# A change to a kernel

A Trainium2 kernel in raw Bass. Each change is traced through the code before it is run; then its result is given, and at the end why.

## The inputs

From the reference program:

~~~python
kernel_name = 'mk_flamingo_gated_d1_seqx_r4_68bb3c'
~~~

The reference program's inputs, by name, type and shape:

~~~text
x: float32 [16, 112, 512]
ctx_512: float32 [16, 375, 128]
g_xattn: float32 [1]
g_ffn: float32 [1]
L0_xattn_Wq: float32 [2048, 512]
L0_xattn_w_kc_q: float32 [16, 128, 384]
L0_xattn_w_kc_kv: float32 [16, 128, 128]
L0_xattn_W_qr: float32 [16, 384, 64]
L0_xattn_W_kr: float32 [16, 128, 64]
L0_xattn_Wo: float32 [512, 2048]
L0_ffn_gate_w: float32 [64, 512]
L0_ffn_gu_w: float32 [64, 256, 512]
L0_ffn_dp_w: float32 [64, 512, 128]
L0_ffn_sh_gate_w: float32 [128, 512]
L0_ffn_sh_up_w: float32 [128, 512]
L0_ffn_sh_down_w: float32 [512, 128]
L0_ffn_sh_gate1_w: float32 [1, 512]
~~~

## The kernel

This version passes the check below. Parts that the changes do not touch are left out, as marked.

~~~python
from contextlib import ExitStack
import numpy as np
import concourse.bass as bass
from concourse import mybir
F32 = mybir.dt.float32
F32R = mybir.dt.float32r
I32 = mybir.dt.int32
U32 = mybir.dt.uint32
ALU = mybir.AluOpType
ACT = mybir.ActivationFunctionType
AX_X = mybir.AxisListType.X
B, S, C = 16, 112, 512
L, D = 375, 128
H, K, Q, R = 16, 128, 384, 64
E, I, TOP = 64, 128, 8
EPS = 1e-5
P = 128
CJ = C // P
QJ = Q // P
LJ, LP = 3, L // 3
GB = 4
NG = B // GB
GT = GB * S
ROWS = H * S
RT = ROWS // P
TR = 96
MT = 3
CAP = TR * MT
# ... lines 29 to 37 left out
def shape_constants():
    sq, cq = rope_tables(S, Q)
    sk, ck = rope_tables(L, D)
    half = Q // 2
# ... lines 42 to 59 left out
class Queue:
    def __init__(self, counts):
        self.ops, self.counts, self.passed = [], counts, {}
    def wait(self, *marks):
        for mark in marks:
            if mark is None:
                continue
            sem, value = mark
            if self.passed.get(id(sem), 0) < value:
                self.passed[id(sem)] = value
                self.ops.append(lambda eng, s=sem, v=value: eng.wait_ge(s, v))
    def do(self, fn, sem=None, by=1):
        if sem is None:
            self.ops.append(lambda eng: fn(eng))
            return None
        self.counts[id(sem)] = self.counts.get(id(sem), 0) + by
        self.ops.append(lambda eng: fn(eng).then_inc(sem, by))
        return sem, self.counts[id(sem)]
# ... lines 78 to 80 left out
def build(nc, a, out):
    with ExitStack() as ctx:
        def sb(name, shape, dt=F32):
            return ctx.enter_context(nc.sbuf_tensor(name, shape, dt))
        def sem(name):
            return ctx.enter_context(nc.semaphore(name))
        counts = {}
        pe, dve, act, pool, sp = (Queue(counts) for _ in range(5))
# ... lines 89 to 94 stand in the diff
        sin_q = sb("sin_q", [P, QJ, S])
        cos_k = sb("cos_k", [LP, LJ, D])
        sin_k = sb("sin_k", [LP, LJ, D])
        ident = sb("ident", [P, P])
        before = sb("before", [S, S])
# ... lines 100 to 102 left out
        minus_half = sb("minus_half", [P, 1])
        gates = sb("gates", [P, 2])
        tanh_g = sb("tanh_g", [P, 2])
# ... lines 106 to 112 left out
                  (shared_out, a["shared_out"])]
        for dst, src in consts:
            const_loaded = sp.do(lambda e, d=dst, s=src: e.dma_start(d[:], s), s_const, 16)
        for n, g in enumerate((a["g_xattn"], a["g_ffn"])):
# ... lines 117 to 122 stand in the diff
            table_clear = sp.do(lambda e, d=dst, s=src: e.dma_start(d, s), s_zero, 16)
# ... lines 124 to 215 stand in the diff
        rank_sb = sb("rank_sb", [S, E])
        scratch_e = sb("scratch_e", [S, E])
        top = sb("top", [S, TOP])
        top_i = sb("top_i", [S, TOP], U32)
        pair = sb("pair", [S, 8, TOP])
        weight = [sb(f"weight{i}", [S, TOP]) for i in range(2)]
        pos_i = [sb(f"pos_i{i}", [S, TOP], I32) for i in range(2)]
        entry = [sb(f"entry{i}", [S, TOP, 2], I32) for i in range(2)]
        small = sb("small", [S, 8])
# ... lines 225 to 233 stand in the diff
        s_xt = sem("s_xt")
        s_xt_ev = sem("s_xt_ev")
        s_qp = sem("s_qp")
        s_qp_ev = sem("s_qp_ev")
# ... lines 238 to 255 stand in the diff
        s_sh = sem("s_sh")
        s_sh_a = sem("s_sh_a")
# ... lines 258 to 282 stand in the diff
            xt_mm[b] = t
            act.wait(t, q_proj_over)
# ... lines 285 to 304 stand in the diff
                n = g * H + h
                pe.wait(w_loaded[n], bank_read[0], *[xt_ready[g * GB + i] for i in range(GB)])
                for j in range(CJ):
                    m = pe.do(lambda e, j=j: e.matmul(bank[0][:, 0:GT], wq[n % NW][:, j, :],
                                                      xn_t[:, j, :, :].rearrange("p b s -> p (b s)"),
                                                      start=(j == 0), stop=(j == CJ - 1)), s_qp)
                act.wait(m, ql_done.get(h - 2))
# ... lines 312 to 314 left out
            def latent(h):
                n = g * H + h
                for j in range(QJ):
                    pe.wait(hk_ready[h], bank_read[1 + j])
                    m = pe.do(lambda e, j=j: e.matmul(bank[1 + j][:, 0:GT], wcq[n % NW][:, j * P:(j + 1) * P],
                                                      q_hk[h % 2][:], start=True, stop=True), s_ql)
                    dve.wait(m, qd_done.get(h - 2))
                    src = bank[1 + j][:, 0:GT].rearrange("p (b s) -> p b s", b=GB)
# ... lines 323 to 328 left out
            def to_context(h):
                n = g * H + h
                pe.wait(rope_done[h], bank_read[4])
                for j in range(2 * QJ):
                    src = (q_cos if j < QJ else q_sin)[h % 2][:, j % QJ, :]
                    m = pe.do(lambda e, j=j, src=src: e.matmul(bank[4][:, 0:GT], m_w[n % NW][:, j, :], src,
# ... lines 335 to 344 stand in the diff
                    last = project(h)
                if 1 <= h <= H:
# ... lines 347 to 452 stand in the diff
                m = pe.do(lambda e, j=j: e.transpose(bank[7][:, j * S:(j + 1) * S], xn2[:, j * P:(j + 1) * P],
                                                     ident[0:S, 0:S]), s_xt)
            xn2_turned[0] = m
            act.wait(m, xn2t_used[0])
            xn2t_ready[0] = bank_read[7] = act.do(
                lambda e: e.activation(xn2_t[:], bank[7][:, 0:CJ * S].rearrange("p (j s) -> p j s", j=CJ), ACT.Copy),
                s_xt_ev)
        def router_and_shared_in(b):
            pe.wait(xn2t_ready[0], bank_read[6])
            parts = [(bank[6][0:S, 0:E + 1], lambda j: xn2_t[:, j, :], lambda j: router_w[:, j, :]),
                     (bank[6][:, 128:128 + S], lambda j: shared_in[:, j, 0:I], lambda j: xn2_t[:, j, :]),
                     (bank[6][:, 256:256 + S], lambda j: shared_in[:, j, I:2 * I], lambda j: xn2_t[:, j, :])]
            for o, lhs, rhs in parts:
                for j in range(CJ):
                    m = pe.do(lambda e, o=o, w=lhs(j), x=rhs(j), j=j: e.matmul(o, w, x, start=(j == 0), stop=(j == CJ - 1)),
                              s_sh)
            xn2t_used[0] = m
            gate, up = bank[6][:, 128:128 + S], bank[6][:, 256:256 + S]
            act.wait(m, base_done[0])
            act.do(lambda e: e.activation(sh_t[:], gate, ACT.Tanh, scale=0.5), s_sh_a)
            th = act.do(lambda e: e.activation(small[:, 0:1], bank[6][0:S, E:E + 1], ACT.Tanh, scale=0.5), s_sh_a)
            dve.wait(th, route_done[0])
            dve.do(lambda e: e.tensor_copy(logit[:], bank[6][0:S, 0:E + 1]), s_route)
            v = dve.do(lambda e: e.scalar_tensor_tensor(sh_v[:], sh_t[:], 1.0, gate, ALU.add, ALU.mult), s_route)
            dve.wait(v)
            sh_ready[0] = bank_read[6] = dve.do(
                lambda e: e.scalar_tensor_tensor(sh_w[:], sh_v[:], 0.5, up, ALU.mult, ALU.mult), s_route)
# ... lines 480 to 495 stand in the diff
            return mark
        def choose(b):
            lg = logit[:, 0:E]
            dve.wait((s_route, counts[id(s_route)]))
# ... lines 500 to 504 left out
            if mask_used[0] is not None:
                dve.wait(mask_used[0])
            mk = chain(lambda e: e.tensor_tensor(mask[:], left[:], lg, ALU.not_equal))
            dve.do(lambda e: e.tensor_copy(pair[:, 0, :], top_i[:]), s_route)
            mx = chain(lambda e: e.tensor_scalar(small[:, 3:4], top[:, 0:1], -1.0, None, ALU.mult))
            act.wait(mx)
            ex = act.do(lambda e: e.activation(pair[:, 1, :], top[:], ACT.Exp, bias=small[:, 3:4],
                                               accum_out=small[:, 4:5]), s_sh_a)
            pe.wait(mk, bank_read[7])
            pe.do(lambda e: e.matmul(bank[7][0:S, 0:E], before[:], mask[:], start=True, stop=False), s_sh)
            rank = pe.do(lambda e: e.matmul(bank[7][0:S, 0:E], ones[:, 0:S], count[:], start=False, stop=True), s_sh)
            dve.wait(ex)
# ... lines 517 to 519 left out
            act.wait(rank, rank_used[0])
            bank_read[7] = act.do(lambda e: e.activation(rank_sb[:], bank[7][0:S, 0:E], ACT.Copy), s_sh_a)
            return bank_read[7]
        mask_used, rank_used = [None], [None]
        def place(b, rank):
            dve.wait(rank)
            for k in range(TOP):
                if k:
                    dve.wait(last)
                last = dve.do(lambda e, k=k: e.scalar_tensor_tensor(
                    scratch_e[:], expert[:], pair[:, 0, k:k + 1], rank_sb[:], ALU.is_equal, ALU.mult,
                    accum_out=pair[:, 2, k:k + 1]), s_route)
            rank_used[0] = last
            dve.wait(last)
            mask_used[0] = dve.do(lambda e: e.tensor_tensor(count[:], count[:], mask[:], ALU.add), s_route)
            ex, r, m, q, t, f, g1 = (pair[:, n, :] for n in (0, 2, 3, 4, 5, 6, 7))
# ... lines 536 to 545 left out
            dve.wait(scattered[b % 2])
            dve.do(lambda e: e.tensor_copy(entry[b % 2][:, :, 0], token[:, b:b + 1].to_broadcast([S, TOP])), s_route)
            chain(lambda e: e.tensor_copy(entry[b % 2][:, :, 1].bitcast(F32), weight[b % 2][:]))
            ready = route_done[0] = dve.do(lambda e: e.scalar_tensor_tensor(
                pos_i[b % 2][:], m, float(NT), t, ALU.mult, ALU.add), s_route)
            dve.wait(ready)
            pool.wait(ready, table_clear)
            for k in range(TOP):
# ... lines 554 to 602 stand in the diff
        NE = 3
        w_gu = [sb(f"w_gu{i}", [P, CJ, 2 * I]) for i in range(NE)]
        w_dp = [sb(f"w_dp{i}", [I, C]) for i in range(NE)]
        w_gu_s = [[sb(f"w_gu_s{i}{p}", [P, CJ, 2 * I], F32R) for p in "hl"] for i in range(2)]
        w_dp_s = [[sb(f"w_dp_s{i}{p}", [I, C], F32R) for p in "hl"] for i in range(3)]
# ... lines 608 to 610 left out
        xg_t = [[sb(f"xg_t{i}{p}", [P, CJ, CAP], F32R) for p in "hl"] for i in range(2)]
# ... lines 612 to 614 left out
        e_inner_s = [[sb(f"e_inner_s{i}{p}", [I, CAP], F32R) for p in "hl"] for i in range(2)]
# ... lines 616 to 626 left out
        s_gu = sem("s_gu")
        s_tanh_e = sem("s_tanh_e")
        s_inner = sem("s_inner")
        s_down = sem("s_down")
# ... lines 631 to 634 left out
        for queue in (pe, dve, act, pool, sp):
            queue.wait(*attention_over)
        totals = pe.do(lambda e: e.matmul(bank[7][0:S, 0:E], ones[:, 0:S], count[:], start=True, stop=True), s_et)
        dve.wait(totals)
        for fn in (lambda e: e.tensor_reduce(total[:, 0:1], bank[7][0:S, 0:E], AX_X, ALU.max),
# ... lines 640 to 642 left out
                   lambda e: e.tensor_copy(rounds[:], total[0:1, 3:4])):
            rounds_ready = dve.do(fn, s_rounds)
            dve.wait(rounds_ready)
        bank_read[7] = rounds_ready
# ... lines 647 to 658 stand in the diff
                ew_loaded[x] = sp.do(lambda e, d=dst, s=src: e.dma_start(d, s), s_ew[x % NE], 16)
        def split_expert(x):
            for full, (high, low), used in ((w_gu[x % NE], w_gu_s[x % 2], gu_done.get(x - 2)),
                                            (w_dp[x % NE], w_dp_s[x % 3], down_done.get(x - 3))):
# ... lines 663 to 666 left out
        def gather(x):
            pool.wait(index_loaded, turned.get(x - NXG // MT))
            for i in range(MT):
                n = x * MT + i
                gathered[n] = pool.do(lambda e, n=n: e.indirect_dma_start(
                    x_g[n % NXG][:], None, xn2_dram, bass.IndirectOffsetOnAxis(ap=index[:, n, 0:1], axis=0)),
                    s_xg[n % NXG], 16)
        def turn(x):
            high, low = xg_t[x % 2]
            for i in range(MT):
                n = x * MT + i
                bk = n % 3
                pe.wait(gathered[n], bank_read[bk])
# ... lines 680 to 683 left out
                src = bank[bk][:, 0:CJ * TR].rearrange("p (j t) -> p j t", j=CJ)
                act.wait(m, gu_done.get(x - 2))
# ... lines 686 to 689 left out
        def inner(x):
            g, u = 3, 4
            pe.wait(ew_split[x], xt_low[x], bank_read[g], bank_read[u])
# ... lines 693 to 699 stand in the diff
            act.wait(m, inner_done.get(x - 2))
            t = act.do(lambda e: e.activation(e_tanh[i][:], bank[g][:, 0:CAP], ACT.Tanh, scale=0.5), s_tanh_e)
            dve.wait(t, down_done.get(x - 2))
# ... lines 703 to 708 left out
            dve.wait(dve.do(lambda e: e.tensor_copy(high[:], e_inner[i][:]), s_inner))
            inner_done[x] = dve.do(lambda e: e.tensor_tensor(low[:], e_inner[i][:], high[:], ALU.subtract), s_inner)
        def down(x):
            for i in range(MT):
                n = x * MT + i
# ... lines 714 to 720 stand in the diff
                    dve.wait(m, added.get(n - NY), index_loaded)
                    r = dve.do(lambda e, n=n, bk=bk, w=w: e.tensor_scalar(y_sb[n % NY][:], bank[bk][0:TR, :], w, None,
                                                                          ALU.mult), s_y_v)
                else:
                    act.wait(m, added.get(n - NY), index_loaded)
# ... lines 726 to 728 left out
        def add(x):
# ... lines 730 to 736 left out
        for x in range(3):
            load_expert(x)
            gather(x)
# ... lines 740 to 745 stand in the diff
            if x < E:
                inner(x)
# ... lines 748 to 756 stand in the diff
        s_loop_gather = sem("s_loop_gather_dma")
        s_loop_add = sem("s_loop_add_dma")
        l_index = sb("l_index", [TR, 2], I32)
# ... lines 760 to 779 left out
        def loop_pool(eng, r, x):
# ... lines 781 to 783 left out
            eng.wait_ge(s_loop_gather, (r * E + x + 1) * 16)
            eng.nop().then_inc(lp["gather"], 1)
            take(eng, "y")
            eng.indirect_dma_start(out, bass.IndirectOffsetOnAxis(ap=l_index[:, 0:1], axis=0), y_sb[0][:], None,
                                   compute_op=ALU.add).then_inc(s_loop_add, 16)
            eng.wait_ge(s_loop_add, (r * E + x + 1) * 16)
# ... lines 790 to 812 left out
        def loop_dve(eng, r, x):
            take(eng, "tanh")
            eng.scalar_tensor_tensor(e_half[0][:, 0:TR], e_tanh[0][:, 0:TR], 1.0, bank[2][:, 0:TR], ALU.add,
                                     ALU.mult).then_inc(lp["half"], 1)
            take(eng, "half")
            eng.scalar_tensor_tensor(e_inner[0][:, 0:TR], e_half[0][:, 0:TR], 0.5, bank[3][:, 0:TR], ALU.mult,
                                     ALU.mult).then_inc(lp["inner"], 1)
        for queue, body in ((sp, loop_sp), (pool, loop_pool), (pe, loop_pe), (act, loop_act), (dve, loop_dve)):
            queue.wait(rounds_ready, *adds_over)
# ... lines 822 to 861 left out
~~~

## The check

Each version is built for the chip and then run in the instruction-level simulator with its race detector on. The run must end, and the outputs must be finite and agree with the reference within bounds. A version can fail by a data race, a semaphore race, a deadlock, NaN or inf, wrong values, a read of memory that it has not written, or a refusal by the build. The simulator fills memory that was never written with NaN and refuses most reads of bytes that still belong to an earlier tile. The race detector takes semaphore waits and drains, with what follows from them, as order. Queue order serves between TensorE's matmuls and transposes, except in the row-tile case below; on another engine it does not order a compute instruction's write after an earlier compute instruction's read, whatever the distance. It also counts as data races, when nothing orders them, two engines on one PSUM bank and 32-partition quadrant, reads included; two matmuls from different row tiles of one tiling mode into one bank and quadrant; and two Pool instructions in which different Q7 cores both read or both write the same 16 partitions, the cores being counted from each operand's start partition. A wait on an engine's compute instruction covers its earlier compute instructions. Most reads of SBUF or PSUM bytes last written under another tensor's name are refused, padding included.

## Change 1, to the kernel above

~~~diff
--- before.py
+++ after.py
@@ -89,6 +89,7 @@
         bank = [ctx.enter_context(nc.psum_tensor(f"bank{i}", [P, 512], F32)) for i in range(8)]
         bank_read = [None] * 8
         m_dram = nc.dram_tensor("m_dram", [H, P, 2 * QJ * D], F32).ap()
+        v_dram = nc.dram_tensor("v_dram", [H, D, C], F32).ap()
         xn2_dram = nc.dram_tensor("xn2_dram", [B * S + CAP, C], F32).ap()
         table = nc.dram_tensor("table", [TR * NT, 2], I32).ap()
         cos_q = sb("cos_q", [P, QJ, S])
@@ -117,6 +118,8 @@
             const_loaded = sp.do(lambda e, n=n, g=g: e.dma_start(gates[:, n:n + 1], g.partition_broadcast(P)),
                                  s_const, 16)
         s_zero = sem("s_zero")
+        s_pad = sem("s_pad")
+        dve.wait(const_loaded)
         table_3d = table.rearrange("(r t) w -> r t w", r=TR)
         for dst, src in ((table_3d, a["c_table"]), (xn2_dram[B * S:, :], a["c_pad_rows"]),
                          (out[B * S:, :], a["c_pad_rows"])):
@@ -124,92 +127,89 @@
         s_tanh = sem("s_tanh")
         act.wait(const_loaded)
         tanh_done = act.do(lambda e: e.activation(tanh_g[:], gates[:], ACT.Tanh), s_tanh)
-        v_w = sb("v_w", [D, H, C])
-        s_fold_ld = sem("s_fold_ld")
-        s_fold = sem("s_fold")
-        s_fold_ev = sem("s_fold_ev")
-        s_m_st = sem("s_m_st")
-        s_v_ld = [sem(f"s_v_ld{i}") for i in range(2)]
-        s_v = sem("s_v")
-        s_v_ev = sem("s_v_ev")
-        with ExitStack() as fold:
-            def fsb(name, shape, dt=F32):
-                return fold.enter_context(nc.sbuf_tensor(name, shape, dt))
-            wqr = fsb("wqr", [R, H, Q])
-            wqr_roll = fsb("wqr_roll", [R, H, Q])
-            wkr = fsb("wkr", [R, H, D])
-            wkv = fsb("wkv", [K, H, D])
-            m_sb = fsb("m_sb", [P, 4, 2 * QJ * D])
-            wo = fsb("wo", [K, 2, C])
+        def fold_weights():
+            s_fold_qr = sem("s_fold_qr")
+            s_fold_kv = sem("s_fold_kv")
+            s_fold = sem("s_fold")
+            s_fold_v = sem("s_fold_v")
+            s_fold_a = sem("s_fold_a")
+            s_m_st = [sem(f"s_m_st{i}") for i in range(2)]
+            s_v_ld = [sem(f"s_v_ld{i}") for i in range(2)]
+            s_v_st = [sem(f"s_v_st{i}") for i in range(2)]
+            for dst, src in ((wqr[:], a["w_qr"]), (wkr[:], a["w_kr"])):
+                qr_loaded = act.do(lambda e, d=dst, s=src: e.dma_start(d, s), s_fold_qr, 16)
+            kv_loaded = act.do(lambda e: e.dma_start(wkv[:], a["w_kv"]), s_fold_kv, 16)
             half = Q // 2
-            for dst, src in ((wqr[:], a["w_qr"]), (wkr[:], a["w_kr"]),
-                             (wqr_roll[:, :, 0:half], a["w_qr"][:, :, half:Q]),
-                             (wqr_roll[:, :, half:Q], a["w_qr"][:, :, 0:half]), (wkv[:], a["w_kv"])):
-                fold_loaded = act.do(lambda e, d=dst, s=src: e.dma_start(d, s), s_fold_ld, 16)
-            pe.wait(fold_loaded)
-            m_stored = []
-            s_m_slot = [sem(f"s_m_slot{i}") for i in range(4)]
+            pieces = [(j, 0, j * P, P) for j in range(QJ)]
+            for j in range(QJ):
+                at, done = (j * P + half) % Q, 0
+                while done < P:
+                    n = min(P - done, Q - at)
+                    pieces.append((QJ + j, done, at, n))
+                    at, done = (at + n) % Q, done + n
+            pe.wait(qr_loaded)
             for h in range(H):
                 b0 = 2 * (h % 4)
                 pe.wait(bank_read[b0], bank_read[b0 + 1])
-                for j in range(2 * QJ):
-                    src = (wqr if j < QJ else wqr_roll)[:, h, (j % QJ) * P:(j % QJ + 1) * P]
-                    m_ready = pe.do(lambda e, o=bank[b0 + j // 3][:, (j % 3) * D:(j % 3 + 1) * D], w=src, h=h:
+                for j, row, at, n in pieces:
+                    m_ready = pe.do(lambda e, o=bank[b0 + j // QJ][row:row + n, (j % QJ) * D:(j % QJ + 1) * D],
+                                    w=wqr[:, h, at:at + n], h=h:
                                     e.matmul(o, w, wkr[:, h, :], start=True, stop=True), s_fold)
-                slot = m_sb[:, h % 4, :]
-                dve.wait(m_ready, m_stored[h - 4] if h >= 4 else None)
-                bank_read[b0] = e0 = dve.do(lambda e, o=slot[:, 0:Q], i=bank[b0][:, 0:Q]: e.tensor_copy(o, i), s_fold_ev)
-                act.wait(m_ready, m_stored[h - 4] if h >= 4 else None)
+                slot = m_sb[:, h % 2, :]
+                dve.wait(m_ready, m_stored[h - 2] if h >= 2 else None)
+                bank_read[b0] = e0 = dve.do(lambda e, o=slot[:, 0:Q], i=bank[b0][:, 0:Q]: e.tensor_copy(o, i), s_fold_v)
+                act.wait(m_ready, m_stored[h - 2] if h >= 2 else None)
                 bank_read[b0 + 1] = e1 = act.do(lambda e, o=slot[:, Q:2 * Q], i=bank[b0 + 1][:, 0:Q]:
-                                                e.activation(o, i, ACT.Copy), s_v_ev)
+                                                e.activation(o, i, ACT.Copy), s_fold_a)
                 sp.wait(e0, e1)
-                m_stored.append(sp.do(lambda e, h=h, i=slot: e.dma_start(m_dram[h], i), s_m_slot[h % 4], 16))
+                m_stored.append(sp.do(lambda e, h=h, i=slot: e.dma_start(m_dram[h], i), s_m_st[h % 2], 16))
             v_done = []
+            pe.wait(kv_loaded)
             for h in range(H):
-                if h >= 2:
-                    sp.wait(v_done[h - 2])
+                sp.wait(v_done[h - 2] if h >= 2 else None)
                 wo_loaded = sp.do(lambda e, h=h: e.dma_start(wo[:, h % 2, :], a["w_o"][h]), s_v_ld[h % 2], 16)
                 bk = h % 8
                 pe.wait(wo_loaded, bank_read[bk])
                 v_done.append(pe.do(lambda e, h=h, bk=bk: e.matmul(bank[bk][:], wkv[:, h, :], wo[:, h % 2, :],
-                                                                   start=True, stop=True), s_v))
-                act.wait(v_done[-1])
-                bank_read[bk] = v_ready = act.do(lambda e, h=h, bk=bk: e.activation(v_w[:, h, :], bank[bk][:], ACT.Copy),
-                                                 s_v_ev)
-            fold_over = [m_stored[h] for h in range(H - 4, H)] + [v_done[-1]]
+                                                                   start=True, stop=True), s_fold))
+                slot = v_sb[h % 2]
+                act.wait(v_done[-1], v_stored[h - 2] if h >= 2 else None)
+                bank_read[bk] = copied = act.do(lambda e, bk=bk, o=slot: e.activation(o[:], bank[bk][:], ACT.Copy), s_fold_a)
+                act.wait(copied)
+                v_stored.append(act.do(lambda e, h=h, i=slot: e.dma_start(v_dram[h], i[:]), s_v_st[h % 2], 16))
+            return [*m_stored[-2:], *v_stored[-2:]]
+        m_stored, v_stored = [], []
         count = sb("count", [S, E])
         rounds = sb("rounds", [1, 1], I32)
         kept_sb = sb
         att_ctx = ExitStack()
         def sb(name, shape, dt=F32):
             return att_ctx.enter_context(nc.sbuf_tensor(name, shape, dt))
-        NW = 4
+        NW = 3
         wq = [sb(f"wq{i}", [P, CJ, K]) for i in range(NW)]
         wcq = [sb(f"wcq{i}", [K, Q]) for i in range(NW)]
         m_w = [sb(f"m_w{i}", [P, 2 * QJ, D]) for i in range(NW)]
+        NV = 2
+        v_raw = [sb(f"v_raw{i}", [D, C]) for i in range(NV)]
+        v_w = [[sb(f"v_w{i}{p}", [D, C], F32R) for p in "hl"] for i in range(NV)]
         xn_t = sb("xn_t", [P, CJ, GB, S])
-        q_hk = [sb(f"q_hk{i}", [K, GT]) for i in range(2)]
-        q_cos = [sb(f"q_cos{i}", [P, QJ, GT]) for i in range(2)]
-        q_sin = [sb(f"q_sin{i}", [P, QJ, GT]) for i in range(2)]
-        q_t = sb("q_t", [D, GB, H, S])
-        NX = 3
-        x_sb = [sb(f"x_sb{i}", [S, C]) for i in range(GB + 1)]
+        NX = 2 * GB
+        x_sb = [sb(f"x_sb{i}", [S, C]) for i in range(NX)]
         kv_raw = sb("kv_raw", [LP, LJ, D])
         kv_tmp = sb("kv_tmp", [LP, LJ, D])
-        kv_r = [sb(f"kv_r{i}", [LP, LJ, D]) for i in range(2)]
-        kv_t = [sb(f"kv_t{i}", [D, L]) for i in range(2)]
+        kv_full = sb("kv_full", [LP, LJ, D])
+        kv_r = [[sb(f"kv_r{i}{p}", [LP, LJ, D], F32R) for p in "hl"] for i in range(2)]
+        kv_t = [[sb(f"kv_t{i}{p}", [D, L + 1], F32R) for p in "hl"] for i in range(2)]
+        for part in (*kv_t[0], *kv_t[1]):
+            dve.do(lambda e, o=part: e.tensor_scalar(o[:, L:L + 1], ident[:, 0:1], 0.0, None, ALU.mult), s_pad)
         NP = 4
-        prob = [sb(f"prob{i}", [P, L]) for i in range(NP)]
-        prob_t = [sb(f"prob_t{i}", [LP, LJ, 512]) for i in range(2)]
         row_max = sb("row_max", [P, NP])
         row_sum = sb("row_sum", [P, NP])
         row_inv = sb("row_inv", [P, NP])
-        c_t = [sb(f"c_t{i}", [D, ROWS]) for i in range(2)]
         xn1 = sb("xn1", [S, C])
-        x2 = sb("x2", [S, C])
         xn2 = sb("xn2", [S, C])
         xn2_t = sb("xn2_t", [P, CJ, S])
-        ln_stats = sb("ln_stats", [S, 16])
+        ln_stats = [sb(f"ln_stats{i}", [S, 16]) for i in range(GB + 1)]
         logit = sb("logit", [S, E + 1])
         left = sb("left", [S, E])
         mask = sb("mask", [S, E])
@@ -225,9 +225,28 @@
         sh_t = sb("sh_t", [I, S])
         sh_v = sb("sh_v", [I, S])
         sh_w = sb("sh_w", [I, S])
-        base = sb("base", [S, C])
-        s_x = [sem(f"s_x{i}") for i in range(GB + 1)]
+        with ExitStack() as turn_ctx:
+            q_hk = [turn_ctx.enter_context(nc.sbuf_tensor(f"q_hk{i}", [K, GT], F32)) for i in range(2)]
+            q_cos = [turn_ctx.enter_context(nc.sbuf_tensor(f"q_cos{i}", [P, QJ, GT], F32)) for i in range(2)]
+            q_sin = [turn_ctx.enter_context(nc.sbuf_tensor(f"q_sin{i}", [P, QJ, GT], F32)) for i in range(2)]
+        prob = [sb(f"prob{i}", [P, L]) for i in range(NP)]
+        TB = 4
+        prob_t = [[sb(f"prob_t{i}{p}", [LP, LJ, TB * P], F32R) for p in "hl"] for i in range(2)]
+        with ExitStack() as fold:
+            def fsb(name, shape, dt=F32):
+                return fold.enter_context(nc.sbuf_tensor(name, shape, dt))
+            wqr = fsb("wqr", [R, H, Q])
+            wkr = fsb("wkr", [R, H, D])
+            wkv = fsb("wkv", [K, H, D])
+            m_sb = fsb("m_sb", [P, 2, 2 * QJ * D])
+            wo = fsb("wo", [K, 2, C])
+            v_sb = [fsb(f"v_sb{i}", [D, C]) for i in range(2)]
+        q_t = [sb(f"q_t{p}", [D, GB, H, S], F32R) for p in "hl"]
+        s_x = [sem(f"s_x{i}") for i in range(NX)]
         s_w = [sem(f"s_w{i}") for i in range(NW)]
+        s_vl = [sem(f"s_vl{i}") for i in range(NV)]
+        s_v_high = sem("s_v_high")
+        s_v_low = sem("s_v_low")
         s_kv = sem("s_kv")
         s_ln = sem("s_ln")
         s_rstd = sem("s_rstd")
@@ -238,18 +257,23 @@
         s_ql = sem("s_ql")
         s_rope = sem("s_rope")
         s_qd = sem("s_qd")
-        s_qd_ev = sem("s_qd_ev")
+        s_qd_high = sem("s_qd_high")
+        s_qd_low = sem("s_qd_low")
         s_krope = sem("s_krope")
         s_kt = sem("s_kt")
-        s_kt_ev = sem("s_kt_ev")
+        s_kt_high = sem("s_kt_high")
+        s_kt_low = sem("s_kt_low")
         s_score = sem("s_score")
         s_max = sem("s_max")
         s_exp = sem("s_exp")
+        s_inv = sem("s_inv")
         s_norm = sem("s_norm")
         s_pt = sem("s_pt")
-        s_pt_ev = sem("s_pt_ev")
+        s_pt_high = sem("s_pt_high")
+        s_pt_low = sem("s_pt_low")
         s_ctx = sem("s_ctx")
-        s_ctx_ev = sem("s_ctx_ev")
+        s_ctx_high = sem("s_ctx_high")
+        s_ctx_low = sem("s_ctx_low")
         s_o = sem("s_o")
         s_x2 = sem("s_x2_made")
         s_route = sem("s_route")
@@ -258,25 +282,44 @@
         s_xn2_st = sem("s_xn2_st")
         s_base_st = sem("s_base_st")
         s_tab = [sem(f"s_tab{i}") for i in range(2)]
+        def products(out_ap, weights, moving, first, last, signal):
+            (wh, wl), (mh, ml) = weights, moving
+            for n, (w, m) in enumerate(((wh, mh), (wh, ml), (wl, mh))):
+                mark = pe.do(lambda e, w=w, m=m, n=n: e.matmul(out_ap, w, m, start=first and n == 0,
+                                                               stop=last and n == 2), signal)
+            return mark
         x_loaded = [None] * B
         x_used = [None] * B
         xt_ready = [None] * B
-        def layer_norm(x_in, x_out, at):
-            st, mv, rs = ln_stats[:, at:at + 6], ln_stats[:, at + 6:at + 8], ln_stats[:, at:at + 1]
+        xt_mm = [None] * B
+        ln_ready = {}
+        ln_used = [None] * (GB + 1)
+        q_proj_over = None
+        def layer_norm_stats(x_in, i):
+            st, mv, rs = ln_stats[i][:, 0:6], ln_stats[i][:, 6:8], ln_stats[i][:, 0:1]
+            dve.wait(ln_used[i])
             dve.wait(dve.do(lambda e: e.bn_stats(st, x_in), s_ln))
             pool.wait(dve.do(lambda e: e.bn_aggr(mv, st), s_ln))
             pool.wait(pool.do(lambda e: e.tensor_scalar(rs, mv[:, 1:2], EPS, None, ALU.add), s_rstd))
-            dve.wait(pool.do(lambda e: e.tensor_tensor(rs, rs, minus_half[0:S, :], ALU.pow), s_rstd))
-            return dve.do(lambda e: e.tensor_scalar(x_out, x_in, mv[:, 0:1], rs, ALU.subtract, ALU.mult), s_ln)
+            return pool.do(lambda e: e.tensor_tensor(rs, rs, minus_half[0:S, :], ALU.pow), s_rstd)
+        def layer_norm_apply(x_in, x_out, i, ready):
+            mv, rs = ln_stats[i][:, 6:8], ln_stats[i][:, 0:1]
+            dve.wait(ready)
+            ln_used[i] = dve.do(lambda e: e.tensor_scalar(x_out, x_in, mv[:, 0:1], rs, ALU.subtract, ALU.mult), s_ln)
+            return ln_used[i]
         def load_x(b):
-            if b >= GB + 1:
-                sp.wait(x_used[b - GB - 1])
-            x_loaded[b] = sp.do(lambda e: e.dma_start(x_sb[b % (GB + 1)][:], a["x"][b * S:(b + 1) * S, :]),
-                                s_x[b % (GB + 1)], 16)
+            if b >= NX:
+                sp.wait(x_used[b - NX])
+            x_loaded[b] = sp.do(lambda e: e.dma_start(x_sb[b % NX][:], a["x"][b * S:(b + 1) * S, :]),
+                                s_x[b % NX], 16)
+        def stats_x(b):
+            dve.wait(x_loaded[b])
+            ln_ready[b] = layer_norm_stats(x_sb[b % NX][:], GB)
         def norm_x(b):
-            dve.wait(x_loaded[b], xt_mm[b - 1] if b else None)
-            n = layer_norm(x_sb[b % (GB + 1)][:], xn1[:], 0)
-            pe.wait(n, bank_read[7])
+            dve.wait(xt_mm[b - 1] if b else None)
+            ln_ready[b] = layer_norm_apply(x_sb[b % NX][:], xn1[:], GB, ln_ready[b])
+        def turn_x(b):
+            pe.wait(ln_ready[b], bank_read[7])
             for j in range(CJ):
                 t = pe.do(lambda e, j=j: e.transpose(bank[7][:, j * S:(j + 1) * S], xn1[:, j * P:(j + 1) * P],
                                                      ident[0:S, 0:S]), s_xt)
@@ -285,20 +328,15 @@
             xt_ready[b] = bank_read[7] = act.do(
                 lambda e: e.activation(xn_t[:, :, b % GB, :], bank[7][:, 0:CJ * S].rearrange("p (j s) -> p j s", j=CJ),
                                        ACT.Copy), s_xt_ev)
-        xt_mm = [None] * B
-        q_proj_over = None
         w_loaded, w_used = [], []
         def load_head(n):
             h, i = n % H, n % NW
-            if n >= NW:
-                sp.wait(w_used[n - NW])
-            else:
-                sp.wait(*fold_over)
+            sp.wait(w_used[n - NW] if n >= NW else None, m_stored[h])
             for dst, src in ((wq[i][:], a["w_q"][h]), (wcq[i][:], a["w_cq"][h]),
                              (m_w[i][:], m_dram[h].rearrange("p (j d) -> p j d", d=D))):
                 mark = sp.do(lambda e, d=dst, s=src: e.dma_start(d, s), s_w[i], 16)
             w_loaded.append(mark)
-        def query_phase(g):
+        def query_phase(g, between):
             nonlocal q_proj_over
             hk_ready, rope_done, ql_done, qd_done = {}, {}, {}, {}
             def project(h):
@@ -335,10 +373,12 @@
                                                                start=(j == 0), stop=(j == 2 * QJ - 1)), s_qd)
                 qd_done[h] = m
                 w_used.append(m)
-                act.wait(m)
-                mark = bank_read[4] = act.do(
-                    lambda e: e.activation(q_t[:, :, h, :], bank[4][:, 0:GT].rearrange("p (b s) -> p b s", b=GB),
-                                           ACT.Copy), s_qd_ev)
+                src = bank[4][:, 0:GT].rearrange("p (b s) -> p b s", b=GB)
+                act.wait(m, *q_t_free)
+                high = act.do(lambda e: e.activation(q_t[0][:, :, h, :], src, ACT.Copy), s_qd_high)
+                dve.wait(high)
+                mark = bank_read[4] = dve.do(lambda e: e.tensor_tensor(q_t[1][:, :, h, :], src, q_t[0][:, :, h, :],
+                                                                       ALU.subtract), s_qd_low)
                 return mark
             for h in range(H + 2):
                 if h < H:
@@ -347,106 +387,148 @@
                     latent(h - 1)
                 if h >= 2:
                     q_ready = to_context(h - 2)
-                if g * H + h + 2 < NG * H and h < H:
-                    load_head(g * H + h + 2)
+                if g * H + h + 1 < NG * H and 1 <= h <= H:
+                    load_head(g * H + h + 1)
+                for fn in between.get(h, ()):
+                    fn()
             q_proj_over = last
             return q_ready
+        q_t_free = []
         kv_ready = [None] * B
         kvr_ready = [None] * B
         kv_used = [None] * B
-        kt_mm = [None] * B
         krope_free = [None]
-        def context(b):
+        scores_over = [None] * B
+        def rope_context(b):
             i = b % 2
             sp.wait(krope_free[0])
             loaded = sp.do(lambda e: e.dma_start(kv_raw[:], a["ctx"][b].rearrange("(j p) d -> p j d", p=LP)), s_kv, 16)
-            pool.wait(loaded, const_loaded, kv_used[b - 2] if b >= 2 else None)
+            pool.wait(loaded, const_loaded, kv_turned[0])
             hd = D // 2
-            pool.do(lambda e: e.tensor_tensor(kv_r[i][:], kv_raw[:], cos_k[:], ALU.mult), s_krope)
+            pool.do(lambda e: e.tensor_tensor(kv_full[:], kv_raw[:], cos_k[:], ALU.mult), s_krope)
             pool.do(lambda e: e.tensor_tensor(kv_tmp[:, :, 0:hd], kv_raw[:, :, hd:D], sin_k[:, :, 0:hd], ALU.mult), s_krope)
             m = pool.do(lambda e: e.tensor_tensor(kv_tmp[:, :, hd:D], kv_raw[:, :, 0:hd], sin_k[:, :, hd:D], ALU.mult),
                         s_krope)
             krope_free[0] = m
             pool.wait(m)
-            kvr_ready[b] = pool.do(lambda e: e.tensor_tensor(kv_r[i][:], kv_r[i][:], kv_tmp[:], ALU.add), s_krope)
+            f = pool.do(lambda e: e.tensor_tensor(kv_full[:], kv_full[:], kv_tmp[:], ALU.add), s_krope)
+            pool.wait(f, kv_used[b - 2] if b >= 2 else None)
+            high, low = kv_r[i]
+            pool.wait(pool.do(lambda e: e.tensor_copy(high[:], kv_full[:]), s_krope))
+            kvr_ready[b] = pool.do(lambda e: e.tensor_tensor(low[:], kv_full[:], high[:], ALU.subtract), s_krope)
+        kv_turned = [None]
+        def turn_context(b):
             pe.wait(kvr_ready[b], bank_read[7])
             for j in range(LJ):
-                t = pe.do(lambda e, j=j: e.transpose(bank[7][:, j * LP:(j + 1) * LP], kv_r[i][:, j, :],
+                t = pe.do(lambda e, j=j: e.transpose(bank[7][:, j * LP:(j + 1) * LP], kv_full[:, j, :],
                                                      ident[0:LP, 0:LP]), s_kt)
+            kv_turned[0] = t
+            high, low = kv_t[b % 2]
             act.wait(t, scores_over[b - 2] if b >= 2 else None)
-            kv_ready[b] = bank_read[7] = act.do(lambda e: e.activation(kv_t[i][:], bank[7][:, 0:L], ACT.Copy), s_kt_ev)
-        scores_over = [None] * B
-        tile_norm, pt_read = {}, {}
+            h = act.do(lambda e: e.activation(high[:, 0:L], bank[7][:, 0:L], ACT.Copy), s_kt_high)
+            dve.wait(h)
+            kv_ready[b] = bank_read[7] = dve.do(lambda e: e.tensor_tensor(low[:, 0:L], bank[7][:, 0:L], high[:, 0:L],
+                                                                          ALU.subtract), s_kt_low)
+        tile_norm, pt_read, exp_done, pt_mm = {}, {}, {}, {}
         ctx_mm = {}
         ctx_ev = {}
-        NB4 = -(-RT // 4)
+        NBK = -(-RT // TB)
         def score_tile(b, t, q_ready):
             n = b * RT + t
             bk, i = n % 3, n % NP
             pe.wait(q_ready, kv_ready[b], bank_read[bk])
-            rows = q_t[:, b % GB, :, :].rearrange("d h s -> d (h s)")[:, t * P:(t + 1) * P]
-            m = pe.do(lambda e: e.matmul(bank[bk][:, 0:L], rows, kv_t[b % 2][:], start=True, stop=True), s_score)
-            scores_over[b] = m
-            dve.wait(m, tile_norm.get(n - NP))
+            rows = [q[:, b % GB, :, :].rearrange("d h s -> d (h s)")[:, t * P:(t + 1) * P] for q in q_t]
+            m = scores_over[b] = products(bank[bk][:, 0:L + 1], rows, [k[:] for k in kv_t[b % 2]], True, True, s_score)
+            dve.wait(m, exp_done.get(n - NP))
             mx = dve.do(lambda e: e.tensor_reduce(row_max[:, i:i + 1], bank[bk][:, 0:L], AX_X, ALU.max, negate=True), s_max)
-            act.wait(mx, pt_mm.get(n - NP), tile_norm.get(n - NP))
-            ex = bank_read[bk] = act.do(lambda e: e.activation(prob[i][:], bank[bk][:, 0:L], ACT.Exp,
-                                                               bias=row_max[:, i:i + 1],
-                                                               accum_out=row_sum[:, i:i + 1]), s_exp)
-            exp_done[n] = ex
-        exp_done, pt_mm = {}, {}
+            act.wait(mx, pt_mm.get(n - NP), inv_done.get(n - NP))
+            exp_done[n] = bank_read[bk] = act.do(
+                lambda e: e.activation(prob[i][:], bank[bk][:, 0:L], ACT.Exp, bias=row_max[:, i:i + 1],
+                                       accum_out=row_sum[:, i:i + 1]), s_exp)
+        inv_done = {}
         def normalise(b, t):
             n = b * RT + t
             i = n % NP
-            dve.wait(exp_done[n])
-            dve.wait(dve.do(lambda e: e.reciprocal(row_inv[:, i:i + 1], row_sum[:, i:i + 1]), s_norm))
-            tile_norm[n] = dve.do(lambda e: e.tensor_scalar(prob[i][:], prob[i][:], row_inv[:, i:i + 1], None, ALU.mult),
-                                  s_norm)
+            dve.wait(exp_done[n], tile_norm.get(n - NP))
+            inv_done[n] = dve.do(lambda e: e.reciprocal(row_inv[:, i:i + 1], row_sum[:, i:i + 1]), s_inv)
+            pool.wait(inv_done[n])
+            tile_norm[n] = pool.do(lambda e: e.tensor_scalar(prob[i][:], prob[i][:], row_inv[:, i:i + 1], None, ALU.mult),
+                                   s_norm)
         def turn_tile(b, t):
             n = b * RT + t
             i, bk = n % NP, 3 + n % 2
-            blk = b * NB4 + t // 4
+            blk = b * NBK + t // TB
             pe.wait(tile_norm[n], bank_read[bk])
             for j in range(LJ):
                 m = pe.do(lambda e, j=j: e.transpose(bank[bk][0:LP, j * P:(j + 1) * P], prob[i][:, j * LP:(j + 1) * LP],
                                                      ident[:]), s_pt)
             pt_mm[n] = m
             src = bank[bk][0:LP, 0:LJ * P].rearrange("p (j r) -> p j r", j=LJ)
-            dst = prob_t[blk % 2][:, :, (t % 4) * P:(t % 4 + 1) * P]
+            high, low = (p[:, :, (t % TB) * P:(t % TB + 1) * P] for p in prob_t[blk % 2])
             act.wait(m, ctx_mm.get(blk - 2))
-            pt_read[n] = bank_read[bk] = act.do(lambda e: e.activation(dst, src, ACT.Copy), s_pt_ev)
-        o_mm = {}
-        def attend(b, blk4):
-            n, width = b * NB4 + blk4, min(4, RT - 4 * blk4) * P
-            pe.wait(pt_read[b * RT + min(4 * blk4 + 3, RT - 1)], kvr_ready[b], bank_read[5])
+            h = act.do(lambda e: e.activation(high, src, ACT.Copy), s_pt_high)
+            dve.wait(h)
+            pt_read[n] = bank_read[bk] = dve.do(lambda e: e.tensor_tensor(low, src, high, ALU.subtract), s_pt_low)
+        def attend(b, blk):
+            n, width = b * NBK + blk, min(TB, RT - TB * blk) * P
+            bk = 5 + n % 2
+            pe.wait(pt_read[b * RT + min(TB * blk + TB - 1, RT - 1)], kvr_ready[b], bank_read[bk])
             for j in range(LJ):
-                m = pe.do(lambda e, j=j: e.matmul(bank[5][:, 0:width], kv_r[b % 2][:, j, :], prob_t[n % 2][:, j, 0:width],
-                                                  start=(j == 0), stop=(j == LJ - 1)), s_ctx)
+                m = products(bank[bk][:, 0:width], [k[:, j, :] for k in kv_r[b % 2]],
+                             [p[:, j, 0:width] for p in prob_t[n % 2]], j == 0, j == LJ - 1, s_ctx)
             ctx_mm[n] = kv_used[b] = m
-            dve.wait(m, o_mm.get(b - 2))
-            ctx_ev[b] = bank_read[5] = dve.do(
-                lambda e: e.tensor_copy(c_t[b % 2][:, blk4 * 512:blk4 * 512 + width], bank[5][:, 0:width]), s_ctx_ev)
-        x2_st = [None]
-        xn2_stored = [None]
-        def project_out(b):
-            pe.wait(ctx_ev[b], v_ready, bank_read[6])
+            high, low = (q[:, b % GB, :, :].rearrange("d h s -> d (h s)")[:, blk * TB * P:blk * TB * P + width] for q in q_t)
+            act.wait(m)
+            h = act.do(lambda e: e.activation(high, bank[bk][:, 0:width], ACT.Copy), s_ctx_high)
+            dve.wait(h)
+            ctx_ev[b] = bank_read[bk] = dve.do(lambda e: e.tensor_tensor(low, bank[bk][:, 0:width], high, ALU.subtract),
+                                               s_ctx_low)
+        v_loaded, v_split, v_used = [], [], []
+        def load_v(n):
+            h, i = n % H, n % NV
+            sp.wait(v_split[n - NV] if n >= NV else None, v_stored[h])
+            v_loaded.append(sp.do(lambda e: e.dma_start(v_raw[i][:], v_dram[h]), s_vl[i], 16))
+        def split_v(n):
+            i = n % NV
+            act.wait(v_loaded[n], v_used[n - NV] if n >= NV else None)
+            high = act.do(lambda e: e.activation(v_w[i][0][:], v_raw[i][:], ACT.Copy), s_v_high)
+            dve.wait(high)
+            v_split.append(dve.do(lambda e: e.tensor_tensor(v_w[i][1][:], v_raw[i][:], v_w[i][0][:], ALU.subtract), s_v_low))
+            if n + NV < NG * H:
+                load_v(n + NV)
+        def project_out(g):
+            batches = range(g * GB, (g + 1) * GB)
+            pe.wait(*[ctx_ev[b] for b in batches], *[bank_read[4 + i] for i in range(GB)])
             for h in range(H):
-                m = pe.do(lambda e, h=h: e.matmul(bank[6][0:S, :], c_t[b % 2][:, h * S:(h + 1) * S], v_w[:, h, :],
-                                                  start=(h == 0), stop=(h == H - 1)), s_o)
-            o_mm[b] = m
-            dve.wait(m, tanh_done, base_done[0], xn2_stored[0], xn2_turned[0])
-            r = bank_read[6] = dve.do(lambda e: e.scalar_tensor_tensor(
-                x2[:], bank[6][0:S, :], tanh_g[0:S, 0:1], x_sb[b % (GB + 1)][:], ALU.mult, ALU.add), s_x2)
-            x_used[b] = r
-            dve.wait(r)
-            n = layer_norm(x2[:], xn2[:], 8)
-            xn2_ready[0] = n
+                n = g * H + h
+                if h == 0:
+                    split_v(n)
+                if h + 1 < H:
+                    split_v(n + 1)
+                pe.wait(v_split[n])
+                for i in range(GB):
+                    m = products(bank[4 + i][0:S, :], [q[:, i, h, :] for q in q_t],
+                                 [v[:] for v in v_w[n % NV]], h == 0, h == H - 1, s_o)
+                v_used.append(m)
+            q_t_free[:] = [m]
+            for b in batches:
+                x = x_sb[b % NX]
+                dve.wait(m, tanh_done)
+                r = bank_read[4 + b % GB] = dve.do(lambda e, b=b, x=x: e.scalar_tensor_tensor(
+                    x[:], bank[4 + b % GB][0:S, :], tanh_g[0:S, 0:1], x[:], ALU.mult, ALU.add), s_x2)
+                dve.wait(r)
+                ln_ready[B + b] = layer_norm_stats(x[:], b % GB)
+        base_done, xn2_turned, xn2_ready, xn2t_ready, sh_ready = [None], [None], [None], [None], [None]
+        xn2t_used = [None]
+        route_done = [None]
+        xn2_stored, base_stored = [None], [None]
+        scattered = [None, None]
+        mask_used, rank_used = [None], [None]
+        def norm_x2(b):
+            dve.wait(xn2_stored[0], xn2_turned[0])
+            xn2_ready[0] = n = layer_norm_apply(x_sb[b % NX][:], xn2[:], b % GB, ln_ready[B + b])
             sp.wait(n)
             xn2_stored[0] = sp.do(lambda e: e.dma_start(xn2_dram[b * S:(b + 1) * S, :], xn2[:]), s_xn2_st, 16)
-        base_done, xn2_turned, xn2_ready, xn2t_ready, sh_ready = [None], [None], [None], [None], [None]
-        xn2t_used = [None]
-        count_used = [None]
-        route_done = [None]
         def turn_xn2(b):
             pe.wait(xn2_ready[0], bank_read[7])
             for j in range(CJ):
@@ -480,16 +562,14 @@
         def shared_down(b):
             pe.wait(sh_ready[0], bank_read[6])
             m = pe.do(lambda e: e.matmul(bank[6][0:S, :], sh_w[:], shared_out[:], start=True, stop=True), s_sh)
-            dve.wait(m, base_stored[0])
+            dve.wait(m)
             dve.wait(dve.do(lambda e: e.tensor_scalar(small[:, 1:2], small[:, 0:1], 1.0, 0.5, ALU.add, ALU.mult), s_route))
             dve.wait(dve.do(lambda e: e.tensor_tensor(small[:, 2:3], small[:, 1:2], tanh_g[0:S, 1:2], ALU.mult), s_route))
             base_done[0] = bank_read[6] = dve.do(lambda e: e.scalar_tensor_tensor(
-                base[:], bank[6][0:S, :], small[:, 2:3], x2[:], ALU.mult, ALU.add), s_route)
+                x_sb[b % NX][:], bank[6][0:S, :], small[:, 2:3], x_sb[b % NX][:], ALU.mult, ALU.add), s_route)
             sp.wait(base_done[0])
-            base_stored[0] = sp.do(lambda e: e.dma_start(out[b * S:(b + 1) * S, :], base[:]), s_base_st, 16)
-        base_stored = [None]
-        scattered = [None, None]
-        count_free = [None]
+            x_used[b] = base_stored[0] = sp.do(
+                lambda e: e.dma_start(out[b * S:(b + 1) * S, :], x_sb[b % NX][:]), s_base_st, 16)
         def chain(fn):
             mark = dve.do(fn, s_route)
             dve.wait(mark)
@@ -554,49 +634,72 @@
                 scattered[b % 2] = pool.do(lambda e, k=k: e.indirect_dma_start(
                     table, bass.IndirectOffsetOnAxis(ap=pos_i[b % 2][:, k:k + 1], axis=0), entry[b % 2][:, k, :], None),
                     s_tab[b % 2], 16)
-        for queue in (pe, dve, act, pool, sp):
-            queue.wait(const_loaded, *fold_over)
+        pe.wait(const_loaded)
         for b in range(GB):
             load_x(b)
+        q_t_free[:] = fold_weights()
         for n in range(2):
             load_head(n)
         for b in range(GB):
+            stats_x(b)
             norm_x(b)
-        context(0)
-        LAG, OUT_LAG = 3, 1
-        pending = []
-        step = 0
+            turn_x(b)
+        rope_context(0)
+        turn_context(0)
+        for n in range(NV):
+            load_v(n)
+        LAG = 3
+        def finish_batch(b, stage):
+            if stage == 0:
+                norm_x2(b)
+            if stage == 1:
+                turn_xn2(b)
+            if stage == 2:
+                router_and_shared_in(b)
+            if stage == 3:
+                shared_down(b)
+                ranks[b] = choose(b)
+            if stage == 4:
+                place(b, ranks[b])
+        ranks = {}
+        between = {}
         for g in range(NG):
-            q_ready = query_phase(g)
+            q_ready = query_phase(g, between)
             for t in range(GB * RT + LAG):
-                step += 1
                 if t >= LAG:
                     b, i = g * GB + (t - LAG) // RT, (t - LAG) % RT
                     turn_tile(b, i)
-                    if i % 4 == 3 or i == RT - 1:
-                        attend(b, i // 4)
-                    if i == RT - 1:
-                        project_out(b)
-                        pending += [(step + 3, lambda b=b: turn_xn2(b)), (step + 5, lambda b=b: router_and_shared_in(b)),
-                                    (step + 7, lambda b=b: shared_down(b)),
-                                    (step + 8, lambda b=b: ranks.append(choose(b))),
-                                    (step + 9, lambda b=b: place(b, ranks[-1]))]
+                    if i % TB == TB - 1 or i == RT - 1:
+                        attend(b, i // TB)
                 if t < GB * RT:
                     b, i = g * GB + t // RT, t % RT
                     score_tile(b, i, q_ready)
-                    if i == 7 and b + 1 < B:
-                        context(b + 1)
-                    if i == 2 and b + GB < B:
-                        load_x(b + GB)
-                    if i == 11 and b + GB < B:
-                        norm_x(b + GB)
+                    if b + 1 < B:
+                        if i == 4:
+                            rope_context(b + 1)
+                        if i == 8:
+                            turn_context(b + 1)
+                    if b + GB < B:
+                        if i == 0:
+                            load_x(b + GB)
+                        if i == 6:
+                            stats_x(b + GB)
+                        if i == 9:
+                            norm_x(b + GB)
+                        if i == 11:
+                            turn_x(b + GB)
                 if 1 <= t <= GB * RT:
                     b, i = g * GB + (t - 1) // RT, (t - 1) % RT
                     normalise(b, i)
-                if t == 0:
-                    ranks = []
-                while pending and (pending[0][0] <= step or t == GB * RT + LAG - 1):
-                    pending.pop(0)[1]()
+            project_out(g)
+            between = {}
+            for i in range(GB):
+                for stage in range(5):
+                    between.setdefault(4 * i + stage, []).append(
+                        lambda b=g * GB + i, stage=stage: finish_batch(b, stage))
+        for step in sorted(between):
+            for fn in between[step]:
+                fn()
         attention_over = [route_done[0], mask_used[0], *scattered, base_stored[0], xn2_stored[0]]
         att_ctx.close()
         sb = kept_sb
@@ -647,12 +750,6 @@
         index_loaded = sp.do(lambda e: e.dma_start(index[:], table_3d[:, 0:MT * E, :]), s_index, 16)
         ew_loaded, ew_split, down_done, gathered, turned, gu_done, inner_done = {}, {}, {}, {}, {}, {}, {}
         xt_high, xt_low, y_ready, added = {}, {}, {}, {}
-        def products(out_ap, weights, moving, first, last):
-            (wh, wl), (mh, ml) = weights, moving
-            for n, (w, m) in enumerate(((wh, mh), (wh, ml), (wl, mh))):
-                mark = pe.do(lambda e, w=w, m=m, n=n: e.matmul(out_ap, w, m, start=first and n == 0,
-                                                               stop=last and n == 2), s_gu)
-            return mark
         def load_expert(x):
             sp.wait(ew_split.get(x - NE))
             for dst, src in ((w_gu[x % NE][:], a["w_gu"][x]), (w_dp[x % NE][:], a["w_dp"][x])):
@@ -693,7 +790,7 @@
             for bk, at in ((g, 0), (u, I)):
                 for j in range(CJ):
                     m = products(bank[bk][:, 0:CAP], [w[:, j, at:at + I] for w in w_gu_s[x % 2]],
-                                 [t[:, j, :] for t in xg_t[x % 2]], j == 0, j == CJ - 1)
+                                 [t[:, j, :] for t in xg_t[x % 2]], j == 0, j == CJ - 1, s_gu)
             gu_done[x] = m
             i = x % 2
             high, low = e_inner_s[i]
@@ -714,7 +811,7 @@
                 bk = 5 + n % 3
                 pe.wait(inner_done[x], bank_read[bk])
                 m = products(bank[bk][0:TR, :], [w[:, i * TR:(i + 1) * TR] for w in e_inner_s[x % 2]],
-                             [w[:] for w in w_dp_s[x % 3]], True, True)
+                             [w[:] for w in w_dp_s[x % 3]], True, True, s_down)
                 down_done[x] = m
                 w = index[:, n, 1:2].bitcast(F32)
                 if i % 2:
@@ -740,6 +837,9 @@
         turn(0)
         split_expert(0)
         for x in range(E + 1):
+            if x + 3 < E:
+                load_expert(x + 3)
+                gather(x + 3)
             if x + 1 < E:
                 turn(x + 1)
                 split_expert(x + 1)
@@ -748,9 +848,6 @@
             if x >= 1:
                 down(x - 1)
                 add(x - 1)
-            if x + 3 < E:
-                load_expert(x + 3)
-                gather(x + 3)
         adds_over = [added[n] for n in range((E - 1) * MT, E * MT)]
         lp = {n: sem(f"s_loop_{n}") for n in ("load", "gather", "turn", "turned", "gu", "tanh", "half", "inner", "down",
                                               "y", "stored")}
~~~

### Trace

1. Hunks in order.
 - Adds `v_dram`, `s_pad` and `dve.wait(const_loaded)`.
 - The fold becomes `fold_weights()`: `wqr_roll` is replaced by `pieces`, `m_sb` has 2 slots, `v_sb` goes to `v_dram`.
 - `NW=3`, `NV=2`, `NX=8`. `kv_r`, `kv_t`, `prob_t`, `q_t` and `v_w` become F32R pairs. `c_t`, `x2` and `base` are gone.
 - `q_hk/q_cos/q_sin` share bytes with `prob/prob_t`; fold buffers share with `q_t`.
 - New semaphores for high and low parts; `products` is moved and takes `signal`.
 - Layer norm is split in two; `load_head` distance changes; `between` is added to `query_phase`.
 - `rope_context`/`turn_context` are split; normalisation's multiply moves to Pool; `attend` uses banks 5 and 6 and writes into `q_t`.
 - `project_out(g)` uses banks 4 to 7.
 - `shared_down` writes `x_sb` in place and stores from it on `s_base_st`; the main loop is rewritten.
 - Expert loads are issued earlier in the loop.

2. Does `pieces` give the rolled weights? Q=384, half=192. j=0: at 192, n=128. j=1: at 320, n=64 into rows 0-63, then at 0, n=64 into rows 64-127. j=2: at 64, n=128. That is index (i+192)%384, what `wqr_roll` held. K=64 starts at partition 0 every time, so there is one row tile, and output starts 0 and 64 are legal. Nothing accumulates, so a cleared bit costs nothing. Closed.

3. Fold slots: copies into `m_sb[h%2]` wait for `m_stored[h-2]`. The `v_sb` copy waits for `v_stored[h-2]`, and its DMA waits for `copied`. The store semaphores are per slot, so at most one DMA is in flight on each. Readers wait for `m_stored[h]` or `v_stored[h]` in `load_head` and `load_v`.

4. Is Pool still behind the constants now that the common wait is gone? Its first use is `minus_half` in `layer_norm_stats`, after a wait for the DVE `bn_aggr`. DVE waited for `const_loaded` before that, so the order carries.

5. Bytes: `q_hk` 3584, `q_cos` and `q_sin` 10752 each, 25088 in all. `prob` (6000) and `prob_t` (24576) cover the same start, 30576 in all. Fold buffers begin after them and take 55296; `q_t` takes 57344 there. The printed large buffers leave room below about 208 KiB.
 - `q_t` after fold: `act.wait(m, *q_t_free)` holds the last stores, which imply all fold matmuls. DVE's low write waits for `high`.
 - `prob` after `q_cos`: exp waits for the max, that waits for a score matmul, which follows `to_context` on PE.
 - Next group: `q_hk` is written after a PE project matmul, behind every attend. Closed.

6. `attend` overwrites `q_t` columns. Block 0 covers tiles 0-3 and is issued when tile 3 is turned; tile 5 has then been scored. Block 3 has width 256, tiles 12 and 13. PE has passed the scores of exactly those columns. ACT waits for m, DVE for h. The last pad column of `kv_t` is written on DVE before `kv_ready`, so 376 columns are defined.

7. Context: `rope_context(b+1)` at i=4 waits for `kv_used[b-1]`, whose last attend was issued at i=2. `kv_full` is rewritten after `kv_turned`, and PE had waited for `kvr_ready`, so Pool's earlier read is covered. `turn_context` waits for a final `scores_over`. `prob`, `row_max`, `row_sum` and `row_inv` have waits at distance NP=4: `pt_mm`, `exp_done`, `inv_done`, `tile_norm`. Closed.

8. Weights: at h, head 16g+h+1 is loaded. For h=2, n=3 waits for `w_used[0]`, appended just before. For h=16, n=17 waits for `w_used[14]`. `load_v(n+2)` waits for `v_split[n]`, and `s_vl` is per slot. Every such wait names a mark already issued, so no cycle appears.

9. Does anything keep the output stores apart? Removed: `dve.wait(m, base_stored[0])`, now `dve.wait(m)`. That line had held store b+1 until store b was complete. The new store is
 `x_used[b] = base_stored[0] = sp.do(... e.dma_start(out[...], x_sb[b % NX][:]), s_base_st, 16)`.
 Marks are b=0: 16, b=1: 32, b=2: 48, b=3: 64, all on one semaphore.
 Before store 1, SP waits for `base_done` of b=1. That comes from DVE, which waited for PE; none of them waited for store 0. `norm_x2` waits for `xn2_stored`, on another semaphore. `load_head` waits for weights. So stores 0 to 3 may all be in flight.

10. Is a partial count awaited? Finishing of batches 0-3 runs inside `query_phase(1)`, stage 3 at h = 3, 7, 11, 15. At t=0 of group 1, b=4, `load_x(8)` runs `sp.wait(x_used[0])`, which is `s_base_st >= 16`. Four stores, 64 increments in total, have been issued with no order between them. The Trainium skill's DMA page says each engine of a DMA posts its own +1, that completion is not FIFO per issuing engine, and that two DMAs in flight sharing a semaphore can let the wait pass before the first has landed. Here increments of stores 1, 2 and 3 can supply the 16. `load_x(9)` at 32 has the same fault. The load behind this wait writes x rows 8 into `x_sb[0]`, which store 0 reads.

11. Could a total-count reading rescue it, as for `const_loaded`? That wait takes the last mark of all its DMAs. `x_used[0]` is 16 out of 64, so it does not. The final `attention_over` takes the full 256 and is sound.

12. The in-place use of `x_sb` in `shared_down`: the write waits for a PE result behind `xn2_ready`, so DVE's earlier read is covered. `s_xn2_st` is serialised by `dve.wait(xn2_stored[0], ...)`. `s_kv` is serialised through `krope_free`.

13. Experts: `load_expert(x+3)` needs `ew_split[x]`, issued one trip earlier. `gather(x+3)` depends on `NXG`, whose line is left out; no finding rests on it.

14. Forecast: the fault is the shared `s_base_st` with partial waits. It lies in the program's order on every schedule, though the stores will probably be finished in time and the numbers right. The load into `x_sb[0]` stands behind that same ambiguous wait, so a semaphore race should be reported first.

Verdict before the run: it fails with a semaphore race (chance of passing: 9 in 100).

### Result

The version passed the check.

## Why change 1 passed

A near version failed with a data race:

~~~text
RaceCondition: Single-core race (core 0)
WRITE(ln_stats4) without proper synchronization with prior op READ(ln_stats4) which is DVE instruction #23, but this WRITE is only synchronized with DVE instructions through #22.
[cut]
~~~

From that version to this one:

~~~diff
--- before.py
+++ after.py
@@ -294,7 +294,9 @@
         xt_mm = [None] * B
         ln_ready = {}
+        ln_used = [None] * (GB + 1)
         q_proj_over = None
         def layer_norm_stats(x_in, i):
             st, mv, rs = ln_stats[i][:, 0:6], ln_stats[i][:, 6:8], ln_stats[i][:, 0:1]
+            dve.wait(ln_used[i])
             dve.wait(dve.do(lambda e: e.bn_stats(st, x_in), s_ln))
             pool.wait(dve.do(lambda e: e.bn_aggr(mv, st), s_ln))
@@ -304,5 +306,6 @@
             mv, rs = ln_stats[i][:, 6:8], ln_stats[i][:, 0:1]
             dve.wait(ready)
-            return dve.do(lambda e: e.tensor_scalar(x_out, x_in, mv[:, 0:1], rs, ALU.subtract, ALU.mult), s_ln)
+            ln_used[i] = dve.do(lambda e: e.tensor_scalar(x_out, x_in, mv[:, 0:1], rs, ALU.subtract, ALU.mult), s_ln)
+            return ln_used[i]
         def load_x(b):
             if b >= NX:
~~~

The place that could most easily have broken is `ln_stats[GB]`, reused for every batch. The old `norm_x` waited for `xt_mm[b - 1]`, a transpose of the normalised `xn1`, before `layer_norm` wrote statistics. The split leaves that wait in `norm_x` and puts `bn_stats` earlier, in `stats_x`, which waits only for `x_loaded[b]`.

In the prologue, `norm_x(0)` reads `mv[:, 0:1]` (column 6) and `rs` (column 0) on DVE. Then `stats_x(1)` writes columns 0:6 and 6:8 on DVE. By the check's rule, queue order on that engine does not order a write after an earlier read. `dve.wait(ln_used[i])` does.

The near version lacks that wait. Its message names `ln_stats4`, the READ as DVE instruction #23 and a WRITE covered only through #22. It does not name the writer: likely the pair is the `tensor_scalar` of `layer_norm_apply` and the next `bn_stats`. Slots 0 to 3, reused by `project_out` in the next group, are guarded by the same line.

The partial waits on `s_base_st` were not reported. Printed lines do order those stores, indirectly. After store 0, SP issues the loads of `load_head` at h=4, PE waits for their full count in `pe.wait(w_loaded[n], ...)` at h=5, and store 1 waits for `base_done`, which comes from later PE work. Stores 1 to 3 are chained in the same way. Whether this is the order that the checker counts is not shown.

The trace in hindsight. Steps 9 to 11 correctly found that four stores share `s_base_st` while `sp.wait(x_used[b - NX])` asks for 16. Step 9 is false where it says that none of them waited for store 0 and that all four may be in flight, and step 10 repeats it with "no order between them": both pass over PE's waits for weight loads issued after each store. Step 14 then forecast a race from this. The run reported none. The DMA page's hazard needs two DMAs in flight on one semaphore. The page also says that an engine's increment lands only after every earlier write from that engine, so the full count of the later 128-partition `m_w` load, which uses all 16 engines, covers the earlier store. Checker and page need not differ here; on the chip this is not run.

The trace never tested the reuse of `ln_stats`. Step 1 says "Layer norm is split in two" and step 4 looks only at Pool's first use. Comparing the old `dve.wait(x_loaded[b], xt_mm[b - 1] if b else None)` with the new `stats_x` would have shown the lost wait and `dve.wait(ln_used[i])` that replaces it.

Step 5 also says the buffers leave room without a total that supports it. The passed build settles the space, not that step.

To carry over. When a helper is split so that its writes run earlier, check which wait used to stand before those writes and what now orders them after the last read of the same scratch, even on one DVE queue. Before calling a partial wait on a shared DMA semaphore ambiguous, look for waits on later DMAs of the same queue that already hold the next one back.
